# A change to a kernel

A Trainium2 kernel in Tile for eight cores. Each change is traced through the code before it is run; then its result is given, and at the end why.

## The inputs

From the reference program:

~~~python
kernel_name = 'mk_xattn_ffn_d1_seqx_r4_a789c2'
~~~

The reference program's inputs, by name, type and shape, before any split over the cores:

~~~text
x: bfloat16 [4, 512, 256]
ctx_1024: bfloat16 [4, 512, 256]
L0_xattn_Wq: bfloat16 [256, 256]
L0_xattn_bq: bfloat16 [256]
L0_xattn_Wo: bfloat16 [256, 256]
L0_xattn_bo: bfloat16 [256]
L0_ffn_gate_w: bfloat16 [8, 256]
L0_ffn_gate_b: bfloat16 [8]
L0_ffn_w1: bfloat16 [8, 256, 352]
L0_ffn_b1: bfloat16 [8, 352]
L0_ffn_w3: bfloat16 [8, 256, 352]
L0_ffn_b3: bfloat16 [8, 352]
L0_ffn_w2: bfloat16 [8, 352, 256]
L0_ffn_b2: bfloat16 [8, 256]
L0_ffn_sw1: bfloat16 [256, 352]
L0_ffn_sb1: bfloat16 [352]
L0_ffn_sw3: bfloat16 [256, 352]
L0_ffn_sb3: bfloat16 [352]
L0_ffn_sw2: bfloat16 [352, 256]
L0_ffn_sb2: bfloat16 [256]
~~~

## The kernel

This version passes the check below.

~~~python
from concourse import mybir
import concourse.bass as bass
from concourse.masks import make_identity
BF = mybir.dt.bfloat16
F32 = mybir.dt.float32
U32 = mybir.dt.uint32
I32 = mybir.dt.int32
AF = mybir.ActivationFunctionType
OP = mybir.AluOpType
AX = mybir.AxisListType
ENG = mybir.EngineType
EPS = 1e-5
NCH = 25
WARM = 5
GROUPS = [list(range(8))]
QLIM, KSCALE = 160.0, 0.4375
def input_shard_spec():
    return {
        "x": (("core_a", "core_b"), "hbm", None),
        "ctx_1024": (("core_a", "core_b"), None, None),
    }
def nosync(tc, a, b, why):
    tc.add_manual_dep(
        a.ins, b.ins.name,
        mybir.DependencyInfo(mybir.DependencyClass.NoSync, mybir.DependencyReason.DATA),
        reason=why,
    )
def kernel(tc, ins, outs):
    nc = tc.nc
    x, ctx = ins["x"], ins["ctx_1024"]
    Wq, bq, Wo, bo = (ins["L0_xattn_" + n] for n in ("Wq", "bq", "Wo", "bo"))
    P = {n: ins["L0_ffn_" + n] for n in ("gate_w", "gate_b", "w1", "b1", "w3", "b3", "w2", "b2", "sw1", "sb1", "sw3", "sb3", "sw2", "sb2")}
    out = outs[0]
    with (
        tc.sbuf_pool(name="cst", bufs=1) as cst,
        tc.sbuf_pool(name="wrk", bufs=2) as wrk,
        tc.psum_pool(name="ps", bufs=1) as ps,
    ):
        def T(shape, dt, name, pool=cst, **k):
            return pool.tile(shape, dt, name=name, **k)
        def SC(dt=F32):
            return scores.tile([128, 1024 if dt == F32 else 2048], dt, name="sc", tag="sc", bufs=2)
        def LB():
            return hidden.tile([128, 512], F32, name="lb", tag="lb", bufs=4)
        def FB(dt=F32):
            return ps.tile([128, 512 if dt == F32 else 1024], dt, name="fb", tag="fb", bufs=2)
        def MB(dt=F32):
            return ps.tile([128, 512 if dt == F32 else 1024], dt, name="mb", tag="mb", bufs=1)
        def OB(dt=F32):
            return ps.tile([128, 512 if dt == F32 else 1024], dt, name="ob", tag="ob", bufs=1)
        xs = T([128, 2, 256], BF, "xs")
        cx = T([128, 4, 256], BF, "cx")
        wq = T([128, 2, 256], BF, "wq")
        wo = T([128, 2, 256], BF, "wo")
        rq = T([2, 128], BF, "rq")
        rows = T([64, 128], BF, "rows")
        bob = T([128, 256], BF, "bob")
        gbb = T([128, 8], BF, "gbb")
        gw = T([8, 256], BF, "gw")
        b2a = T([128, 256], BF, "b2a")
        nc.scalar.dma_start(out=xs[:], in_=x[0].rearrange("(j p) d -> p j d", p=128))
        nc.sync.dma_start(out=cx[:], in_=ctx[0].rearrange("(j p) d -> p j d", p=128))
        nc.sync.dma_start(out=wq[:], in_=Wq[:, :].rearrange("(k p) d -> p k d", p=128))
        nc.sync.dma_start(out=rq[:], in_=bq[:].rearrange("(k p) -> k p", p=128))
        nc.scalar.preload_act_table_set("natural_log_exp_and_others")
        ident = T([128, 128], BF, "ident")
        make_identity(nc, ident[:])
        zero = T([128, 512], BF, "zero")
        nc.vector.memset(zero[:], 0.0)
        epst = T([128, 1], F32, "epst")
        nc.vector.memset(epst[:], EPS)
        mask = T([128, 8, 128], BF, "mask")
        nc.vector.memset(mask[:], 1.0)
        for hs in (0, 4):
            m = mask[:, hs:hs + 4, :]
            nc.gpsimd.affine_select(out=m, in_=m, compare_op=OP.is_ge, fill=0.0, base=-16 * hs,
                                    pattern=[[-16, 4], [0, 128]], channel_multiplier=1)
            nc.gpsimd.affine_select(out=m, in_=m, compare_op=OP.is_ge, fill=0.0, base=16 * hs + 15,
                                    pattern=[[16, 4], [0, 128]], channel_multiplier=-1)
        vaug = T([128, 4, 16, 17], BF, "vaug")
        nc.vector.memset(vaug[:, :, :, 16:17], 1.0)
        nc.vector.memset(rows[:], 0.0)
        nc.vector.memset(b2a[:], 0.0)
        ones = T([128, 1], BF, "ones")
        nc.vector.memset(ones[:], 1.0)
        iota8 = T([128, 8], F32, "iota8")
        nc.gpsimd.iota(iota8[:], pattern=[[1, 8]], base=0, channel_multiplier=0, allow_small_or_imprecise_dtypes=True)
        w1 = T([128, 2, 3168], BF, "w1")
        w3 = T([128, 2, 3168], BF, "w3")
        w2 = T([128, NCH, 256], BF, "w2")
        nc.sync.dma_start(out=wo[:], in_=Wo[:, :].rearrange("(k p) d -> p k d", p=128))
        nc.sync.dma_start(out=bob[:], in_=bo[:].partition_broadcast(128))
        nc.sync.dma_start(out=gw[:], in_=P["gate_w"][:, :])
        for w, src in ((w1, "sw1"), (w3, "sw3")):
            nc.sync.dma_start(out=w[:, :, 2816:3168], in_=P[src][:, :].rearrange("(k p) h -> p k h", p=128))
        nc.sync.dma_start(out=rows[2:24, :], in_=P["b1"][:, :].flatten().rearrange("(c p) -> c p", p=128))
        nc.sync.dma_start(out=rows[24:26, :], in_=P["sb1"][0:256].rearrange("(c p) -> c p", p=128))
        nc.sync.dma_start(out=rows[26:27, 0:96], in_=P["sb1"][256:352].rearrange("(c p) -> c p", p=96))
        nc.sync.dma_start(out=rows[27:49, :], in_=P["b3"][:, :].flatten().rearrange("(c p) -> c p", p=128))
        nc.sync.dma_start(out=rows[49:51, :], in_=P["sb3"][0:256].rearrange("(c p) -> c p", p=128))
        nc.sync.dma_start(out=rows[51:52, 0:96], in_=P["sb3"][256:352].rearrange("(c p) -> c p", p=96))
        nc.sync.dma_start(out=gbb[:], in_=P["gate_b"][:].partition_broadcast(128))
        for e0 in (0, 2, 4, 6):
            for w, src in ((w1, "w1"), (w3, "w3")):
                for k in range(2):
                    nc.sync.dma_start(
                        out=w[:, k, e0 * 352:(e0 + 2) * 352].rearrange("p (e h) -> p e h", e=2),
                        in_=P[src][e0:e0 + 2, k * 128:(k + 1) * 128, :].rearrange("e p h -> p e h"),
                    )
        nc.sync.dma_start(out=w2[:, 22:24, :], in_=P["sw2"][0:256, :].rearrange("(c p) d -> p c d", p=128))
        nc.sync.dma_start(out=w2[0:96, 24, :], in_=P["sw2"][256:352, :])
        nc.sync.dma_start(out=b2a[0:8, :], in_=P["b2"][:, :])
        nc.sync.dma_start(out=b2a[8:9, :], in_=P["sb2"][:].unsqueeze(0))
        w2f = P["w2"][:, :, :].rearrange("e h d -> (e h) d")
        for a, b in ((0, 11), (11, 22)):
            nc.sync.dma_start(out=w2[:, a:b, :], in_=w2f[a * 128:b * 128, :].rearrange("(c p) d -> p c d", p=128))
        st = T([128, 2, 6], F32, "st")
        mv = T([128, 2, 2], F32, "mv")
        rstd = T([128, 2], F32, "rstd")
        xn = T([128, 2, 256], BF, "xn")
        xnT = [T([128, 2, 128], BF, f"xnT{j}") for j in range(2)]
        QT = [[T([128, 128], BF, f"QT{j}{c}") for c in range(2)] for j in range(2)]
        KT = [T([128, 512], BF, f"KT{c}") for c in range(2)]
        bqb = T([128, 2], BF, "bqb")
        bq32 = T([128, 2], F32, "bq32")
        Qb = [[[T([128, 4, 128], BF, f"Qb{j}{c}{h}") for h in range(2)] for c in range(2)] for j in range(2)]
        ctT = [T([128, 512], BF, f"ctT{k}") for k in range(2)]
        sqK = [T([128, 512], BF, f"sqK{c}") for c in range(2)]
        sqQ = [[T([128, 128], BF, f"sqQ{j}{c}") for c in range(2)] for j in range(2)]
        indK = T([128, 8], BF, "indK")
        gm = T([128, 1], F32, "gm")
        gf = T([128, 1], BF, "gf")
        gi = T([1, 1], I32, "gi")
        cB = T([128, 256], F32, "cB")
        xr = T([128, 2, 256], F32, "xr")
        U = [T([128, NCH, 128], BF, f"U{j}") for j in range(2)]
        H = [T([128, NCH, 128], BF, f"H{j}") for j in range(2)]
        rwp = [T([128, 128], BF, f"rwp{j}") for j in range(2)]
        x2 = [T([128, 256], F32, f"x2{j}") for j in range(2)]
        x2T = [T([128, 2, 128], BF, f"x2T{j}") for j in range(2)]
        rw = [T([128, 8], F32, f"rw{j}") for j in range(2)]
        rwT = [T([128, 128], BF, f"rwT{j}") for j in range(2)]
        biasT = T([128, 64], F32, "biasT")
        gwT = T([128, 2, 8], BF, "gwT")
        for j in range(2):
            nc.gpsimd.memset(U[j][:, 24, :], 0.0)
            nc.gpsimd.memset(rwp[j][:], 0.0)
            nc.gpsimd.memset(rwp[j][:, 8:9], 1.0)
        def xstats(j):
            nc.vector.bn_stats(st[:, j, :], xs[:, j, :])
        def xaggr(j):
            nc.vector.bn_aggr(mv[:, j, :], st[:, j, :])
        def xrstd(j):
            nc.scalar.activation(rstd[:, j:j + 1], mv[:, j, 1:2], AF.Ln, bias=epst[:])
            nc.scalar.activation(rstd[:, j:j + 1], rstd[:, j:j + 1], AF.Exp, scale=-0.5)
        def xnorm(j):
            nc.vector.tensor_scalar(xn[:, j, :], xs[:, j, :], mv[:, j, 0:1], rstd[:, j:j + 1], OP.subtract, OP.mult)
        def xtrans(j, bank=MB):
            p = bank(BF)
            for k in range(2):
                nc.tensor.transpose(p[:, k * 128:(k + 1) * 128], xn[:, j, k * 128:(k + 1) * 128], ident[:])
            nc.vector.tensor_copy(xnT[j][:].rearrange("p k t -> p (k t)"), p[:, 0:256])
        def qproj(j, c, pool):
            q = pool()
            for k in range(2):
                nc.tensor.matmul(q[:, 0:128], wq[:, k, c * 128:(c + 1) * 128], xnT[j][:, k, :], start=k == 0, stop=k == 1)
            nc.vector.tensor_scalar(QT[j][c][:], q[:, 0:128], bq32[:, c:c + 1], None, OP.add)
        def qmask(j, c, h, eng):
            eng.tensor_tensor(Qb[j][c][h][:], QT[j][c][:].unsqueeze(1).to_broadcast([128, 4, 128]),
                              mask[:, 4 * h:4 * h + 4, :], OP.mult)
        def kproj(c):
            kp = FB()
            for k in range(2):
                nc.tensor.matmul(kp[:], wq[:, k, c * 128:(c + 1) * 128], ctT[k][:], start=k == 0, stop=k == 1)
            return kp
        def vproj(t2, eng):
            vp = FB()
            for t in (2 * t2, 2 * t2 + 1):
                for k in range(2):
                    nc.tensor.matmul(vp[:, (t % 2) * 256:(t % 2) * 256 + 256], ctT[k][:, t * 128:(t + 1) * 128], wq[:, k, :], start=k == 0, stop=k == 1)
            (eng.copy if eng is nc.scalar else eng.tensor_copy)(
                vaug[:, 2 * t2:2 * t2 + 2, :, 0:16], vp[:].rearrange("p (t h d) -> p t h d", t=2, d=16))
        def gwt(bank):
            rps = bank(BF)
            for k in range(2):
                nc.tensor.transpose(rps[:, 8 * k:8 + 8 * k], gw[:, k * 128:(k + 1) * 128], ident[0:8, 0:8])
            nc.vector.tensor_copy(gwT[:], rps[:, 0:16].rearrange("p (k e) -> p k e", k=2))
        def biast(bank):
            rps = bank(BF)
            nc.tensor.transpose(rps[:, 0:64], rows[:], ident[0:64, 0:64])
            nc.vector.tensor_copy(biasT[:], rps[:, 0:64])
        def residual(bank):
            cbp = bank()
            for c in range(2):
                nc.tensor.matmul(cbp[:, 0:256], bqb[:, c:c + 1].to_broadcast([128, 128]), wo[:, c, :], start=c == 0, stop=c == 1)
            nc.vector.tensor_tensor(cB[:], cbp[:, 0:256], bob[:], OP.add)
            for j in range(2):
                nc.gpsimd.tensor_tensor(xr[:, j, :], xs[:, j, :], cB[:], OP.add)
        def guard_squares():
            for c in range(2):
                nc.vector.tensor_tensor(sqK[c][:], KT[c][:], KT[c][:], OP.mult)
                for j in range(2):
                    nc.vector.tensor_tensor(sqQ[j][c][:], QT[j][c][:], QT[j][c][:], OP.mult)
        def guard_flag(bank):
            gp = bank()
            for c in range(2):
                for t in range(4):
                    i = c * 4 + t
                    nc.tensor.matmul(gp[:, i * 8:(i + 1) * 8], sqK[c][:, t * 128:(t + 1) * 128], indK[:], start=True, stop=True)
                for j in range(2):
                    i = 8 + c * 2 + j
                    nc.tensor.matmul(gp[:, i * 8:(i + 1) * 8], sqQ[j][c][:], mask[:, :, 0], start=True, stop=True)
            nc.vector.tensor_reduce(gm[:], gp[:, 0:96], AX.X, OP.max)
            nc.vector.tensor_scalar(gf[:], gm[:], QLIM, None, OP.is_gt)
        def guard_sum(bank):
            gp = bank()
            nc.tensor.matmul(gp[0:1, 0:1], gf[:], ones[:], start=True, stop=True)
            nc.vector.tensor_copy(gi[:], gp[0:1, 0:1])
        att = {}
        def S(k):
            j, s, p2 = k // 8, (k % 8) // 2, k % 2
            c, h = s // 2, s % 2
            sc = SC()
            for i in range(2):
                t = 2 * p2 + i
                nc.tensor.matmul(sc[:, i * 512:(i + 1) * 512], KT[c][:, t * 128:(t + 1) * 128],
                                 Qb[j][c][h][:].rearrange("p h q -> p (h q)"), start=True, stop=True)
            att[k] = sc
        def E(k):
            j, s, p2 = k // 8, (k % 8) // 2, k % 2
            if p2 == 0:
                att["pt", j, s] = T([128, 4, 512], BF, "pt", wrk)
            pt = att["pt", j, s]
            nc.scalar.activation(pt[:, 2 * p2:2 * p2 + 2, :], att.pop(k)[:].rearrange("p (t n) -> p t n", t=2), AF.Exp, scale=0.25)
        def PV(k):
            j, s = k // 8, (k % 8) // 2
            if s == 0:
                att["o", j] = OB()
            ov = att["o", j][:, 0:272].rearrange("p (h d) -> p h d", d=17)
            pt = att.pop(("pt", j, s))
            for h in range(4):
                for t in range(4):
                    nc.tensor.matmul(ov[:, 4 * s + h, :], pt[:, t, h * 128:(h + 1) * 128], vaug[:, t, 4 * s + h, :],
                                     start=t == 0, stop=t == 3)
        def normalise(at, o):
            ov = o[:, 0:272].rearrange("p (h d) -> p h d", d=17)
            rs = T([128, 16], F32, "rs", wrk)
            nc.vector.reciprocal(rs[:], ov[:, :, 16])
            nc.vector.tensor_tensor(at[:].rearrange("p (h d) -> p h d", d=16), ov[:, :, 0:16],
                                    rs[:].unsqueeze(2).to_broadcast([128, 16, 16]), OP.mult)
        def finish_attention(j):
            at = att["at", j] = T([128, 256], BF, "at", wrk)
            normalise(at, att["o", j])
            with tc.If(unsafe > 0, preferred_fallthrough_block=False):
                o = OB()
                ov = o[:, 0:272].rearrange("p (h d) -> p h d", d=17)
                for h in range(16):
                    s = MB()
                    nc.tensor.matmul(s[:], Qb[j][h // 8][h // 4 % 2][:, h % 4, :], KT[h // 8][:], start=True, stop=True)
                    mx = T([128, 1], F32, "mx", wrk)
                    pn = T([128, 512], BF, "pn", wrk)
                    pT = T([128, 4, 128], BF, "pT", wrk)
                    nc.vector.tensor_reduce(mx[:], s[:], AX.X, OP.max)
                    nc.vector.tensor_scalar(mx[:], mx[:], -0.25, None, OP.mult)
                    nc.scalar.activation(pn[:], s[:], AF.Exp, bias=mx[:], scale=0.25)
                    tp = MB(BF)
                    for t in range(4):
                        nc.tensor.transpose(tp[:, t * 128:(t + 1) * 128], pn[:, t * 128:(t + 1) * 128], ident[:])
                    nc.vector.tensor_copy(pT[:].rearrange("p t q -> p (t q)"), tp[:, 0:512])
                    for t in range(4):
                        nc.tensor.matmul(ov[:, h, :], pT[:, t, :], vaug[:, t, h, :], start=t == 0, stop=t == 3)
                normalise(at, o)
        def mid(j):
            def turn(dst, src):
                tp = MB(BF)
                for k in range(2):
                    nc.tensor.transpose(tp[:, k * 128:(k + 1) * 128], src[:, k * 128:(k + 1) * 128], ident[:])
                nc.vector.tensor_copy(dst[:].rearrange("p k t -> p (k t)"), tp[:, 0:256])
            at = att["at", j]
            aT = T([128, 2, 128], BF, "aT", wrk)
            turn(aT, at)
            yield "aT"
            op = MB()
            for k in range(2):
                nc.tensor.matmul(op[:, 0:256], aT[:, k, :], wo[:, k, :], start=k == 0, stop=k == 1)
            nc.vector.tensor_tensor(x2[j][:], op[:, 0:256], xr[:, j, :], OP.add)
            s2 = T([128, 6], F32, "s2", wrk)
            m2 = T([128, 2], F32, "m2", wrk)
            r2 = T([128, 1], F32, "r2", wrk)
            nc.vector.bn_stats(s2[:], x2[j][:])
            nc.vector.bn_aggr(m2[:], s2[:])
            yield "x2"
            nc.scalar.activation(r2[:], m2[:, 1:2], AF.Ln, bias=epst[:])
            nc.scalar.activation(r2[:], r2[:], AF.Exp, scale=-0.5)
            yield "r2"
            x2n = T([128, 256], BF, "x2n", wrk)
            nc.vector.tensor_scalar(x2n[:], x2[j][:], m2[:, 0:1], r2[:], OP.subtract, OP.mult)
            xf = T([128, 256], F32, "xf", wrk)
            xl = T([128, 256], BF, "xl", wrk)
            xlT = T([128, 2, 128], BF, "xlT", wrk)
            nc.gpsimd.tensor_scalar(xf[:], x2[j][:], m2[:, 0:1], r2[:], OP.subtract, OP.mult)
            nc.gpsimd.tensor_tensor(xl[:], xf[:], x2n[:], OP.subtract)
            yield "x2n"
            turn(x2T[j], x2n)
            yield "x2T"
            turn(xlT, xl)
            yield "xlT"
            lg = MB()
            for n, (v, k) in enumerate([(v, k) for v in (x2T[j], xlT) for k in range(2)]):
                nc.tensor.matmul(lg[:, 0:8], v[:, k, :], gwT[:, k, :], start=n == 0, stop=n == 3)
            nm = T([128, 1], F32, "nm", wrk)
            ex = T([128, 8], F32, "ex", wrk)
            se = T([128, 1], F32, "se", wrk)
            sm = T([128, 8], F32, "sm", wrk)
            bi = T([128, 8], F32, "bi", wrk)
            t8 = T([128, 8], F32, "t8", wrk)
            i8 = T([128, 8], U32, "i8", wrk)
            f2 = T([128, 2], F32, "f2", wrk)
            r0 = T([128, 8], F32, "r0", wrk)
            nc.vector.tensor_reduce(nm[:], lg[:, 0:8], AX.X, OP.max, negate=True)
            yield "logits"
            att["exp", j] = nc.scalar.activation(ex[:], lg[:, 0:8], AF.Exp, bias=nm[:], accum_out=se[:])
            yield "ex"
            nc.vector.reciprocal(se[:], se[:])
            yield
            nc.vector.tensor_scalar(sm[:], ex[:], se[:], None, OP.mult)
            yield
            nc.vector.tensor_tensor(bi[:], sm[:], gbb[:], OP.add)
            yield
            nc.vector.max(t8[:], bi[:])
            yield
            nc.vector.max_index(i8[:], t8[:], bi[:])
            yield
            nc.vector.tensor_copy(f2[:], i8[:, 0:2])
            yield
            nc.vector.scalar_tensor_tensor(r0[:], iota8[:], f2[:, 0:1], sm[:], OP.is_equal, OP.mult)
            nc.vector.scalar_tensor_tensor(rw[j][:], iota8[:], f2[:, 1:2], sm[:], OP.is_equal, OP.mult)
            yield
            nc.vector.tensor_tensor(rw[j][:], rw[j][:], r0[:], OP.add)
            yield
            nc.vector.tensor_copy(rwp[j][:, 0:8], rw[j][:])
            yield
            tp = MB(BF)
            nc.tensor.transpose(tp[:, 0:128], rwp[j][:], ident[:])
            nc.vector.tensor_copy(rwT[j][:], tp[:, 0:128])
            yield "rw"
        tails = []
        class Unit:
            def __init__(self, j, cs):
                self.j, self.cs = j, [(i, c, 96 if c == 24 else 128) for i, c in enumerate(cs)]
            def mm(self, bank):
                self.b, self.a = bank(), bank()
                for wt, f in ((w3, self.b), (w1, self.a)):
                    for i, c, m in self.cs:
                        for k in range(2):
                            nc.tensor.matmul(f[0:m, i * 128:(i + 1) * 128], wt[:, k, c * 128:c * 128 + m],
                                             x2T[self.j][:, k, :], start=k == 0, stop=k == 1)
            def bias(self, eng):
                self.tb = []
                for i, c, m in self.cs:
                    tb = T([128, 128], BF, "tb", wrk, bufs=14)
                    self.tb.append(tb)
                    b, b3c = self.b[0:m, i * 128:(i + 1) * 128], biasT[0:m, 27 + c:28 + c]
                    if eng == "act":
                        nc.scalar.activation(tb[0:m, :], b, AF.Identity, bias=b3c)
                    else:
                        nc.vector.tensor_scalar(tb[0:m, :], b, b3c, None, OP.add)
            def prod(self):
                for i, c, m in self.cs:
                    nc.vector.scalar_tensor_tensor(U[self.j][0:m, c, :], self.a[0:m, i * 128:(i + 1) * 128], biasT[0:m, 2 + c:3 + c],
                                                   self.tb[i][0:m, :], OP.add, OP.mult)
                    while tails and next(tails[0], "end") == "end":
                        tails.pop(0)
        def silu(j, c0, c1):
            a = nc.scalar.activation(H[j][:, c0:c1, :], U[j][:, c0:c1, :], AF.Silu)
            nosync(tc, a, att["exp", 1], "silu table after the exps")
        cuts = {352 * e // 128: (352 * e % 128, i) for i, e in enumerate((1, 2, 3, 5, 6, 7))}
        w2lo = T([128, 6, 256], BF, "w2lo")
        w2hi = T([128, 6, 256], BF, "w2hi")
        def split_w2():
            for c, (r, i) in cuts.items():
                nc.gpsimd.affine_select(out=w2lo[:, i, :], in_=w2[:, c, :], compare_op=OP.is_ge, fill=0.0,
                                        base=r - 1, pattern=[[0, 256]], channel_multiplier=-1)
                nc.gpsimd.affine_select(out=w2hi[:, i, :], in_=w2[:, c, :], compare_op=OP.is_ge, fill=0.0,
                                        base=-r, pattern=[[0, 256]], channel_multiplier=1)
        fin = [T([128, 256], BF, f"fin{j}") for j in range(2)]
        def layer2(j, banks):
            z = MB()
            for c in (22, 23, 24):
                m = 96 if c == 24 else 128
                nc.tensor.matmul(z[:, 0:256], H[j][0:m, c, :], w2[0:m, c, :], start=c == 22, stop=False)
            nc.tensor.matmul(z[:, 0:256], rwT[j][:], b2a[:], start=False, stop=True)
            acc = T([128, 256], F32, "acc", wrk)
            nc.vector.tensor_tensor(acc[:], z[:, 0:256], x2[j][:], OP.add)
            yield
            for e in range(8):
                oe = banks[e % len(banks)]()
                lo, hi = 352 * e, 352 * (e + 1)
                parts = []
                for c in range(lo // 128, (hi + 127) // 128):
                    w = w2[:, c, :]
                    if c in cuts:
                        w = (w2hi if c * 128 < lo else w2lo)[:, cuts[c][1], :]
                    parts.append((c, w))
                oo = oe[:, 0:256]
                for n, (c, w) in enumerate(parts):
                    nc.tensor.matmul(oo, H[j][:, c, :], w, start=n == 0, stop=n == len(parts) - 1)
                nc.vector.scalar_tensor_tensor(fin[j][:] if e == 7 else acc[:], oo, rw[j][:, e:e + 1], acc[:], OP.mult, OP.add)
                yield
        every = [T([128, 8, 256], BF, f"every{j}") for j in range(2)]
        def send(j, fin):
            with tc.collective(replica_groups=GROUPS, shared_outs=[every[j][:]], sems=1) as cc:
                (recv,) = cc.sems
                cc.remote_dma_broadcast_einops(every[j][:], fin[:], remote_sem=recv, repeat="R p f -> S p R f")
                cc.wait_inc(recv, 16, acquire=[every[j][:]])
            nc.sync.dma_start(out=out[:].flatten_outer_dims().rearrange("(r j p) d -> p j r d", j=2, p=128)[:, j], in_=every[j][:])
        def run(g, n=1000):
            for _ in range(n):
                if next(g, "end") == "end":
                    return
        def until(g, mark):
            for m in g:
                if m == mark:
                    return
        ordered = tc.manual_schedule(engines={ENG.PE, ENG.Activation, ENG.DVE})
        ordered.__enter__()
        scores_pool = tc.psum_pool(name="scores", bufs=1)
        scores = scores_pool.__enter__()
        junk = SC()
        for i in range(WARM):
            nc.tensor.matmul(junk[:, 0:512], zero[:, 0:128], zero[:], start=True, stop=True)
        xstats(0)
        xaggr(0)
        ctp = [OB(BF), FB(BF)]
        for k in range(2):
            for t in range(4):
                nc.tensor.transpose(ctp[k][:, t * 128:(t + 1) * 128], cx[:, t, k * 128:(k + 1) * 128], ident[:])
        nc.scalar.copy(ctT[0][:], ctp[0][:, 0:512])
        nc.vector.tensor_copy(ctT[1][:], ctp[1][:, 0:512])
        xrstd(0)
        xstats(1)
        kp0 = kproj(0)
        xnorm(0)
        xtrans(0)
        nc.scalar.copy(KT[0][:], kp0[:])
        bp = OB(BF)
        nc.tensor.transpose(bp[:, 0:2], rq[:], ident[0:2, 0:2])
        xaggr(1)
        xrstd(1)
        nc.vector.tensor_copy(bq32[:], bp[:, 0:2])
        nc.vector.tensor_copy(bqb[:], bp[:, 0:2])
        qproj(0, 0, MB)
        qmask(0, 0, 0, nc.vector)
        kp1 = kproj(1)
        nc.scalar.copy(KT[1][:], kp1[:])
        vproj(0, nc.scalar)
        S(0)
        S(1)
        xnorm(1)
        qmask(0, 0, 1, nc.vector)
        E(0)
        E(1)
        vproj(1, nc.vector)
        qproj(0, 1, MB)
        xtrans(1, OB)
        qmask(0, 1, 0, nc.vector)
        S(2)
        E(2)
        S(3)
        E(3)
        qproj(1, 0, MB)
        qmask(1, 0, 0, nc.vector)
        qmask(1, 0, 1, nc.gpsimd)
        PV(1)
        S(4)
        E(4)
        qmask(0, 1, 1, nc.vector)
        qproj(1, 1, FB)
        qmask(1, 1, 0, nc.gpsimd)
        qmask(1, 1, 1, nc.gpsimd)
        S(5)
        E(5)
        nc.vector.tensor_scalar(indK[:], mask[:, :, 0], KSCALE, None, OP.mult)
        guard_squares()
        PV(3)
        residual(FB)
        S(6)
        E(6)
        guard_flag(MB)
        S(7)
        E(7)
        PV(5)
        gwt(FB)
        S(8)
        E(8)
        guard_sum(FB)
        biast(MB)
        S(9)
        E(9)
        PV(7)
        unsafe = nc.values_load(gi[0:1, 0:1], engines=[ENG.PE, ENG.DVE, ENG.Activation], min_val=0, max_val=128)
        finish_attention(0)
        m0 = mid(0)
        S(10)
        E(10)
        until(m0, "aT")
        S(11)
        E(11)
        until(m0, "x2")
        until(m0, "r2")
        S(12)
        E(12)
        PV(9)
        S(13)
        E(13)
        PV(11)
        until(m0, "x2n")
        until(m0, "x2T")
        S(14)
        E(14)
        A = [Unit(0, cs) for cs in [(22, 23, 24)] + [(c, c + 1) for c in range(0, 22, 2)]]
        B = [Unit(1, cs) for cs in [(22, 23, 24)] + [tuple(range(c, c + 3)) for c in range(0, 18, 3)] + [(18, 19), (20, 21)]]
        def dve(u):
            u.mm(FB)
            u.bias("dve")
            u.prod()
        dve(A[1])
        S(15)
        E(15)
        PV(13)
        until(m0, "xlT")
        A[0].mm(FB)
        until(m0, "logits")
        until(m0, "ex")
        PV(15)
        finish_attention(1)
        ordered.__exit__(None, None, None)
        scores_pool.__exit__(None, None, None)
        hidden_pool = tc.psum_pool(name="hidden", bufs=1)
        hidden = hidden_pool.__enter__()
        m1 = mid(1)
        with tc.high_priority():
            until(m1, "x2T")
        A[0].bias("act")
        A[0].prod()
        banks = [LB, LB, FB]
        for n, u in enumerate(A[2:]):
            u.mm(banks[n % 3])
            u.bias("act")
            u.prod()
        run(m0)
        split_w2()
        with tc.high_priority():
            until(m1, "ex")
        for n, u in enumerate(B[:3]):
            u.mm(banks[(n + 1) % 3])
            u.bias("act")
            u.prod()
        silu(0, 22, 25)
        silu(0, 0, 6)
        silu(0, 6, 12)
        run(m1)
        for n, u in enumerate(B[3:6]):
            u.mm(banks[(n + 1) % 3])
            u.bias("act")
            u.prod()
        silu(0, 12, 17)
        silu(0, 17, 22)
        l2a = layer2(0, (OB, MB))
        run(l2a, 4)
        for n, u in enumerate(B[6:]):
            u.mm(banks[(n + 1) % 3])
            u.bias("act")
            u.prod()
        silu(1, 22, 25)
        silu(1, 0, 6)
        silu(1, 6, 12)
        silu(1, 12, 17)
        silu(1, 17, 22)
        run(l2a)
        l2b = layer2(1, (OB, MB))
        run(l2b)
        hidden_pool.__exit__(None, None, None)
        send(0, fin[0])
        send(1, fin[1])
~~~

## The check

Each version is built for the chip and then run in the instruction-level simulator with its race detector on. The run must end, and the outputs must be finite and agree with the reference within bounds. A version can fail by a data race, a semaphore race, a deadlock, NaN or inf, wrong values, a read of memory that it has not written, or a refusal by the build. The simulator fills memory that was never written with NaN and refuses most reads of bytes that still belong to an earlier tile. Tile gives a tile its slot at its first write; tiles of one tag take their slots in the order in which the code first writes them, while other ready work may be reordered; a deadlock over slots is found when the kernel is built.

## Change 1, to the kernel above

~~~diff
--- before.py
+++ after.py
@@ -81,7 +81,7 @@
         nc.vector.memset(vaug[:, :, :, 16:17], 1.0)
         nc.vector.memset(rows[:], 0.0)
         nc.vector.memset(b2a[:], 0.0)
-        ones = T([128, 1], BF, "ones")
+        ones = T([128, 128], BF, "ones")
         nc.vector.memset(ones[:], 1.0)
         iota8 = T([128, 8], F32, "iota8")
         nc.gpsimd.iota(iota8[:], pattern=[[1, 8]], base=0, channel_multiplier=0, allow_small_or_imprecise_dtypes=True)
@@ -130,7 +130,8 @@
         indK = T([128, 8], BF, "indK")
         gm = T([128, 1], F32, "gm")
         gf = T([128, 1], BF, "gf")
-        gi = T([1, 1], I32, "gi")
+        gi = T([128, 1], I32, "gi")
+        slow = [T([128, 256], BF, f"slow{j}") for j in range(2)]
         cB = T([128, 256], F32, "cB")
         xr = T([128, 2, 256], F32, "xr")
         U = [T([128, NCH, 128], BF, f"U{j}") for j in range(2)]
@@ -146,6 +147,7 @@
             nc.gpsimd.memset(U[j][:, 24, :], 0.0)
             nc.gpsimd.memset(rwp[j][:], 0.0)
             nc.gpsimd.memset(rwp[j][:, 8:9], 1.0)
+            nc.gpsimd.memset(slow[j][:], 0.0)
         def xstats(j):
             nc.vector.bn_stats(st[:, j, :], xs[:, j, :])
         def xaggr(j):
@@ -214,8 +216,8 @@
             nc.vector.tensor_scalar(gf[:], gm[:], QLIM, None, OP.is_gt)
         def guard_sum(bank):
             gp = bank()
-            nc.tensor.matmul(gp[0:1, 0:1], gf[:], ones[:], start=True, stop=True)
-            nc.vector.tensor_copy(gi[:], gp[0:1, 0:1])
+            nc.tensor.matmul(gp[:, 0:1], ones[:], gf[:], start=True, stop=True)
+            nc.vector.tensor_copy(gi[:], gp[:, 0:1])
         att = {}
         def S(k):
             j, s, p2 = k // 8, (k % 8) // 2, k % 2
@@ -248,28 +250,31 @@
             nc.vector.reciprocal(rs[:], ov[:, :, 16])
             nc.vector.tensor_tensor(at[:].rearrange("p (h d) -> p h d", d=16), ov[:, :, 0:16],
                                     rs[:].unsqueeze(2).to_broadcast([128, 16, 16]), OP.mult)
+        def shifted_attention():
+            with tc.If(unsafe > 0, preferred_fallthrough_block=False):
+                for j in range(2):
+                    o = OB()
+                    ov = o[:, 0:272].rearrange("p (h d) -> p h d", d=17)
+                    for h in range(16):
+                        s = MB()
+                        nc.tensor.matmul(s[:], Qb[j][h // 8][h // 4 % 2][:, h % 4, :], KT[h // 8][:], start=True, stop=True)
+                        mx = T([128, 1], F32, "mx", wrk)
+                        pn = T([128, 512], BF, "pn", wrk)
+                        pT = T([128, 4, 128], BF, "pT", wrk)
+                        nc.vector.tensor_reduce(mx[:], s[:], AX.X, OP.max)
+                        nc.vector.tensor_scalar(mx[:], mx[:], -0.25, None, OP.mult)
+                        nc.scalar.activation(pn[:], s[:], AF.Exp, bias=mx[:], scale=0.25)
+                        tp = MB(BF)
+                        for t in range(4):
+                            nc.tensor.transpose(tp[:, t * 128:(t + 1) * 128], pn[:, t * 128:(t + 1) * 128], ident[:])
+                        nc.vector.tensor_copy(pT[:].rearrange("p t q -> p (t q)"), tp[:, 0:512])
+                        for t in range(4):
+                            nc.tensor.matmul(ov[:, h, :], pT[:, t, :], vaug[:, t, h, :], start=t == 0, stop=t == 3)
+                    normalise(slow[j], o)
         def finish_attention(j):
             at = att["at", j] = T([128, 256], BF, "at", wrk)
             normalise(at, att["o", j])
-            with tc.If(unsafe > 0, preferred_fallthrough_block=False):
-                o = OB()
-                ov = o[:, 0:272].rearrange("p (h d) -> p h d", d=17)
-                for h in range(16):
-                    s = MB()
-                    nc.tensor.matmul(s[:], Qb[j][h // 8][h // 4 % 2][:, h % 4, :], KT[h // 8][:], start=True, stop=True)
-                    mx = T([128, 1], F32, "mx", wrk)
-                    pn = T([128, 512], BF, "pn", wrk)
-                    pT = T([128, 4, 128], BF, "pT", wrk)
-                    nc.vector.tensor_reduce(mx[:], s[:], AX.X, OP.max)
-                    nc.vector.tensor_scalar(mx[:], mx[:], -0.25, None, OP.mult)
-                    nc.scalar.activation(pn[:], s[:], AF.Exp, bias=mx[:], scale=0.25)
-                    tp = MB(BF)
-                    for t in range(4):
-                        nc.tensor.transpose(tp[:, t * 128:(t + 1) * 128], pn[:, t * 128:(t + 1) * 128], ident[:])
-                    nc.vector.tensor_copy(pT[:].rearrange("p t q -> p (t q)"), tp[:, 0:512])
-                    for t in range(4):
-                        nc.tensor.matmul(ov[:, h, :], pT[:, t, :], vaug[:, t, h, :], start=t == 0, stop=t == 3)
-                normalise(at, o)
+            nc.vector.copy_predicated(at[:], gi[:].to_broadcast([128, 256]), slow[j][:])
         def mid(j):
             def turn(dst, src):
                 tp = MB(BF)
@@ -291,7 +296,7 @@
             nc.vector.bn_aggr(m2[:], s2[:])
             yield "x2"
             nc.scalar.activation(r2[:], m2[:, 1:2], AF.Ln, bias=epst[:])
-            nc.scalar.activation(r2[:], r2[:], AF.Exp, scale=-0.5)
+            att["exp"] = nc.scalar.activation(r2[:], r2[:], AF.Exp, scale=-0.5)
             yield "r2"
             x2n = T([128, 256], BF, "x2n", wrk)
             nc.vector.tensor_scalar(x2n[:], x2[j][:], m2[:, 0:1], r2[:], OP.subtract, OP.mult)
@@ -319,8 +324,24 @@
             r0 = T([128, 8], F32, "r0", wrk)
             nc.vector.tensor_reduce(nm[:], lg[:, 0:8], AX.X, OP.max, negate=True)
             yield "logits"
-            att["exp", j] = nc.scalar.activation(ex[:], lg[:, 0:8], AF.Exp, bias=nm[:], accum_out=se[:])
-            yield "ex"
+            if j == 0:
+                nc.scalar.activation(ex[:], lg[:, 0:8], AF.Exp, bias=nm[:], accum_out=se[:])
+                yield "ex"
+            else:
+                th = T([128, 8], F32, "th", wrk)
+                nh = T([128, 1], F32, "nh", wrk)
+                nc.vector.tensor_scalar(nh[:], nm[:], 0.5, None, OP.mult)
+                a = nc.scalar.activation(th[:], lg[:, 0:8], AF.Tanh, bias=nh[:], scale=0.5)
+                nosync(tc, a, att["exp"], "tanh table after the exps")
+                yield "ex"
+                nc.vector.tensor_scalar(ex[:], th[:], -1.0, 1.0, OP.mult, OP.add)
+                yield
+                nc.vector.reciprocal(ex[:], ex[:])
+                yield
+                nc.vector.scalar_tensor_tensor(ex[:], th[:], 1.0, ex[:], OP.add, OP.mult)
+                yield
+                nc.vector.tensor_reduce(se[:], ex[:], AX.X, OP.add)
+                yield
             nc.vector.reciprocal(se[:], se[:])
             yield
             nc.vector.tensor_scalar(sm[:], ex[:], se[:], None, OP.mult)
@@ -373,7 +394,7 @@
                         tails.pop(0)
         def silu(j, c0, c1):
             a = nc.scalar.activation(H[j][:, c0:c1, :], U[j][:, c0:c1, :], AF.Silu)
-            nosync(tc, a, att["exp", 1], "silu table after the exps")
+            nosync(tc, a, att["exp"], "silu table after the exps")
         cuts = {352 * e // 128: (352 * e % 128, i) for i, e in enumerate((1, 2, 3, 5, 6, 7))}
         w2lo = T([128, 6, 256], BF, "w2lo")
         w2hi = T([128, 6, 256], BF, "w2hi")
@@ -499,6 +520,7 @@
         E(9)
         PV(7)
         unsafe = nc.values_load(gi[0:1, 0:1], engines=[ENG.PE, ENG.DVE, ENG.Activation], min_val=0, max_val=128)
+        shifted_attention()
         finish_attention(0)
         m0 = mid(0)
         S(10)
@@ -544,41 +566,45 @@
         A[0].bias("act")
         A[0].prod()
         banks = [LB, LB, FB]
-        for n, u in enumerate(A[2:]):
-            u.mm(banks[n % 3])
+        nb = [0]
+        def L1(u):
+            u.mm(banks[nb[0] % 3])
+            nb[0] += 1
             u.bias("act")
             u.prod()
+        for u in A[2:]:
+            L1(u)
         run(m0)
         split_w2()
-        with tc.high_priority():
-            until(m1, "ex")
-        for n, u in enumerate(B[:3]):
-            u.mm(banks[(n + 1) % 3])
-            u.bias("act")
-            u.prod()
+        L1(B[0])
+        L1(B[1])
         silu(0, 22, 25)
         silu(0, 0, 6)
+        L1(B[2])
+        l2a = layer2(0, (OB, MB))
+        l2b = layer2(1, (OB, MB))
+        run(l2a, 2)
         silu(0, 6, 12)
+        until(m1, "ex")
+        L1(B[3])
+        run(l2a, 2)
+        silu(0, 12, 17)
         run(m1)
-        for n, u in enumerate(B[3:6]):
-            u.mm(banks[(n + 1) % 3])
-            u.bias("act")
-            u.prod()
-        silu(0, 12, 17)
+        L1(B[4])
+        run(l2a, 1)
         silu(0, 17, 22)
-        l2a = layer2(0, (OB, MB))
-        run(l2a, 4)
-        for n, u in enumerate(B[6:]):
-            u.mm(banks[(n + 1) % 3])
-            u.bias("act")
-            u.prod()
+        L1(B[5])
+        run(l2a, 1)
+        L1(B[6])
+        run(l2a, 1)
         silu(1, 22, 25)
         silu(1, 0, 6)
+        L1(B[7])
+        L1(B[8])
         silu(1, 6, 12)
         silu(1, 12, 17)
         silu(1, 17, 22)
         run(l2a)
-        l2b = layer2(1, (OB, MB))
         run(l2b)
         hidden_pool.__exit__(None, None, None)
         send(0, fin[0])
~~~

### Trace

1. The hunks, in order.
- `ones` grows from [128,1] to [128,128] BF.
- `gi` becomes [128,1] I32, and two new SBUF tiles `slow0`/`slow1` of [128,256] BF appear.
- `slow[j]` gets a GpSimd memset to 0.
- `guard_sum` swaps its operands and writes gp[:, 0:1] on 128 partitions.
- The `tc.If` leaves `finish_attention` for a new `shifted_attention`, which loops over j = 0, 1 and uses the tags ob, mb, mx, pn, pT and rs. `finish_attention` now ends in `copy_predicated`.
- `att["exp"]` records the Exp of `r2`. For j == 1 the logits exponential becomes a Tanh plus DVE arithmetic, with new tiles th and nh. `silu` takes its edge from `att["exp"]`.
- `shifted_attention()` is called after `values_load` and before `finish_attention(0)`.
- The tail is reordered with `L1`, a bank counter `nb`, and an earlier interleaved `l2a`.

2. Space and first writers. `ones` adds 254 bytes per partition, `slow` adds 2 × 512 and `gi` is negligible, which is small growth. The bytes of `slow[j]` that `copy_predicated` reads are first written by `nc.gpsimd.memset(slow[j][:], 0.0)`, so they are defined when the branch is not taken. `ones` is filled by its memset of the whole tile.

3. guard_sum. `nc.tensor.matmul(gp[:, 0:1], ones[:], gf[:], ...)` has stationary [128 K, 128 M] and moving [128 K, 1]. Output is [128,1], each row the sum of gf, from 0 to 128. The copy writes `gi[:]` on all 128 partitions, and `values_load(gi[0:1, 0:1])` still reads row 0. The sum is the same as before, replicated.

4. copy_predicated. The output is `at[:]` [128,256] BF, the mask is `gi[:].to_broadcast([128, 256])`, the data is `slow[j][:]`; all lie in SBUF and start at partition 0. The two SBUF inputs share a start quadrant, so the VectorE hazard for inputs that start in different quadrants does not arise. The Trainium skill does not say which mask dtypes the instruction accepts; an integer mask of the same shape shows no conflict on the printed lines.

5. Now the moved branch. Does the `ob` slot come free when the If needs it? The tag has one slot: `ps.tile(..., name="ob", tag="ob", bufs=1)`. Occupants in code order:
- ctp[0]: read by `nc.scalar.copy(ctT[0][:], ctp[0][:, 0:512])`, then free.
- bp: read by the copies into bq32 and bqb, then free.
- the tile of `xtrans(1, OB)`: read by its tensor_copy, then free.
- `att["o", 0] = OB()`, allocated in PV(1) with s == 0 and first written there. PV(3), PV(5) and PV(7) write its other columns.

6. Readers of `att["o", 0]`. The only one is `normalise(at, att["o", j])` inside `finish_attention(0)`: the DVE reciprocal of ov[:, :, 16] and the DVE tensor_tensor on ov[:, :, 0:16]. Until these have run, the tile keeps the slot.

7. The order in the changed text is PV(7), `values_load`, `shifted_attention()`, `finish_attention(0)`. In the If, trip j = 0 does `o = OB()`. For h = 0: s = MB(), a score matmul, max, Exp, four transposes, pT copy, then `nc.tensor.matmul(ov[:, h, :], pT[:, t, :], ...)` at t = 0. That is o's first write, so o must take the single ob slot there, and the slot still belongs to `att["o", 0]`. Its release depends on the DVE normalise of `finish_attention(0)`.

8. Can that normalise move ahead of the If? The region runs under `tc.manual_schedule(engines={ENG.PE, ENG.Activation, ENG.DVE})`, entered before the warm-up and left only after `finish_attention(1)`. So DVE takes its instructions in the written order. The If contains DVE work (the max reduce, the pT copy, `normalise(slow[j], o)`), and it is scheduled as a discrete unit. The normalise of `att["o", 0]` stands behind it on DVE.

9. The cycle then: PE's PV write in the If waits for the slot of `att["o", 0]`; that slot waits for the DVE normalise; that normalise waits for the If to be issued. The If's own DVE work for h = 0 does not help, since the next DVE item needed is outside the block. A run-time value of `unsafe` equal to 0 does not avoid it, because slots are assigned at build time for the body as written. In the earlier text the call `normalise(at, att["o", j])` preceded `o = OB()` in the same function, so the slot was released first; the move removes exactly that.

10. Could o get another bank? `bufs=1` on ob gives no second slot, and `scores` (2 slots of 4096 bytes, 4 banks) plus fb 2, mb 1 and ob 1 fill all 8 banks. So no.

11. The mb slot inside the If: s is read by the reduce and by the Exp before `tp = MB(BF)` is written, and tp by its copy before the next s. The last MB tile before it, from `biast(MB)`, has its copy already issued. That tag is clear. In trip j = 1 the second `OB()` follows `normalise(slow[0], o)`, so it also closes.

12. Tanh softmax. nm = −max, nh = −max/2, th = tanh((l − max)/2), and (1 + th)/(1 − th) = exp(l − max). As th ≤ 0, 1 − th is at least 1, so no division by zero. `se` is the sum by reduce, written before its reciprocal.

13. `att["exp"]`: m1 has run to "x2T" before any `silu`, so the edge source is the Exp in mid(1). The Tanh for j == 1 comes after that Exp in the same generator.

14. Tail coverage of H[0]: z needs chunks 22–24, and e0 needs 0–2, both after `silu(0, 0, 6)`. e1 and e2 reach chunk 8, after 6–12. e3 ends at chunk 10. e4 and e5 reach 13 and 16, after 12–17. e6 and e7 follow 17–22. Each layer2 PSUM tile is consumed before its yield, so ob and mb alternate cleanly with m1's MB uses.

15. Weighing: the arithmetic, shapes and tail order hold. The deciding fact is the single ob slot: `shifted_attention()` asks for it while `att["o", 0]` still awaits its reader, which is fixed behind the If in DVE order. This is certain on every schedule the manual order allows, so the forecast is a slot deadlock found when the kernel is built.

Verdict before the run: it deadlocks (chance of passing: 4 in 100).

### Result

The version deadlocked.

~~~text
concourse.bass_interp.DeadlockException: Deadlock detected!
Tile ob_496 (needed by I-495, BassTileConditionalBlock from kernel.py::254) is waiting for a slot of tag 'ob' (without tag= or offset=, a tile's tag is its name) of pool 'ps' (bufs=1); all of that tag's slots are held by ob_346.
If the tiles on a line above must be live at the same time, raise bufs= for their tag or give some of them another tag.
Core 0, ins I-1082, InstReciprocal from kernel.py::250 deadlocked waiting for instruction I-495, BassTileConditionalBlock from kernel.py::254 to start in instruction I-1082
Core 0, ins I-1082, InstReciprocal from kernel.py::250 deadlocked waiting for instruction I-1078, InstReciprocal from kernel.py::250 to start in instruction I-1082
Core 0, ins I-1083, InstTensorTensor from kernel.py::251 deadlocked waiting for instruction I-1082, InstReciprocal from kernel.py::250 to complete in instruction I-1083
Core 0, ins I-1084, InstCopyPredicated from kernel.py::277 deadlocked waiting for instruction I-1083, InstTensorTensor from kernel.py::251 to complete in instruction I-1084
Core 0, ins I-1084, InstCopyPredicated from kernel.py::277 deadlocked waiting for instruction I-787, InstTensorTensor from kernel.py::251 to complete in instruction I-1084
Core 0, ins I-1086, InstMatmult from kernel.py::228 deadlocked waiting for instruction I-495, BassTileConditionalBlock from kernel.py::254 to start in instruction I-1086
Core 0, ins I-1087, InstMatmult from kernel.py::228 deadlocked waiting for instruction I-1086, InstMatmult from kernel.py::228 to start in instruction I-1087
Core 0, ins I-1089, InstActivation from kernel.py::236 deadlocked waiting for instruction I-1087, InstMatmult from kernel.py::228 to complete in instruction I-1089
Core 0, ins I-1089, InstActivation from kernel.py::236 deadlocked waiting for instruction I-1086, InstMatmult from kernel.py::228 to complete in instruction I-1089
Core 0, ins I-1089, InstActivation from kernels/tile_own_275af8da0
~~~

## Trying a fix

Steps 7 to 9 found it: `ob_496`, needed by the If I-495, wants the one slot that `ob_346` (`att["o", 0]`) holds; its reader, reciprocal I-1082, waits for I-495. The message is cut after I-1089. The repair must place that `normalise` before the If, keeping `copy_predicated` after it.

~~~diff
--- before.py
+++ after.py
@@ -275,4 +275,6 @@
             at = att["at", j] = T([128, 256], BF, "at", wrk)
             normalise(at, att["o", j])
+            if j == 0:
+                shifted_attention()
             nc.vector.copy_predicated(at[:], gi[:].to_broadcast([128, 256]), slow[j][:])
         def mid(j):
@@ -521,5 +523,4 @@
         PV(7)
         unsafe = nc.values_load(gi[0:1, 0:1], engines=[ENG.PE, ENG.DVE, ENG.Activation], min_val=0, max_val=128)
-        shifted_attention()
         finish_attention(0)
         m0 = mid(0)
~~~

Both readers of `att["o", 0]` now precede the If in DVE order, so its first `OB()` finds the slot free; the second follows `normalise(slow[0], o)`. No tile is added, and the two `rs` slots are reused only after their reads. One branch still serves both trips, before either `copy_predicated`. What remains is the risk that the deadlock hid a fault in the int32 mask, the Tanh softmax or the interleaved tail, whose slots and chunk coverage look sound. Chance of passing: 85 in 100.

The patched version passed the check.

The run confirms that with this order the build ends and the check's inputs pass; the patched version was not run on a chip. It cures the fault: the slot's reader comes first. One branch for both trips stays; only the first `normalise` moves ahead of it. "The repair must place" is too strong: `o` could take the free `mb` slot, with `s` and `tp` moved to `fb`.

## Why change 1 failed

Tag `ob` has `bufs=1`, and a tile keeps its slot until its last reader. Under a `tc.manual_schedule` that lists DVE, a reader on DVE cannot pass a block that is scheduled as a unit and contains DVE work. The rule comes from the code and the way Tile orders and places tiles. In the earlier kernel `normalise(at, att["o", j])` stood before `o = OB()` in the same function, so the reader was already ahead of the block.

On a chip. The build stops while the instructions are being ordered, so no program exists and nothing reaches a chip.

The trace in hindsight. The forecast before the run of change 1 was right, and steps 5 to 9 decided it. Step 9 puts the wait at PE's write inside the If, while the message puts it at the conditional block itself, which does not start. The cycle is the same either way.

Step 10's bank count holds: scores 4, fb 2, mb 1, ob 1. Its "So no" does not follow from it. Full banks rule out a second `ob` slot, but the `mb` and `fb` slots are free when the block starts, since the copies in `biast(MB)` and `guard_sum(FB)` stand ahead of it.

The patched version's pass settles, for the check, the doubt in step 4 about an I32 mask in `copy_predicated`, and supports steps 12 to 14 on the Tanh softmax and the reordered tail. Whether the branch with `unsafe` above 0 gives right values is not shown by any printed run.

To carry over. When a block that allocates from a one-slot tag is moved earlier under a manual engine order, check that the last reader of that tag's current tile does not come to stand behind the block on an engine that the block uses.
